# A change to a kernel

A Trainium2 kernel in raw Bass. Each change is traced through the code before it is run; then its result is given, and at the end why.

## The inputs

From the reference program:

~~~python
kernel_name = 'mk_seq_postln_d1_jaxref_r8_7f67aa'
~~~

The reference program's inputs, by name, type and shape:

~~~text
L0_attn_X: float32 [1, 1024, 256]
L0_attn_W_in: float32 [768, 256]
L0_attn_b_in: float32 [768]
L0_attn_W_out: float32 [256, 256]
L0_attn_b_out: float32 [256]
L0_ffn_gate_w: float32 [256, 8]
L0_ffn_fc1_w: float32 [8, 256, 256]
L0_ffn_fc1_b: float32 [8, 256]
L0_ffn_fc2_w: float32 [8, 256, 256]
L0_ffn_fc2_b: float32 [8, 256]
L0_ffn_alpha: float32 [8]
~~~

## The kernel

This version passes the check below. Parts that the changes do not touch are left out, as marked.

~~~python
from contextlib import ExitStack
import numpy as np
import concourse.bass as bass
from concourse import mybir
ALU = mybir.AluOpType
PE, DVE, SP = mybir.EngineType.PE, mybir.EngineType.DVE, mybir.EngineType.SP
BF16 = mybir.dt.bfloat16
I32 = mybir.dt.int32
ACT = mybir.ActivationFunctionType
AX_X = mybir.AxisListType.X
F32 = mybir.dt.float32
F32R = mybir.dt.float32r
P = 128
ROPE_THETA = 10000.0
LN_EPS = 1e-5
NORM_FLOOR = 1e-12
SLOT_TILES = 14
STEPS = 21
# ... lines 19 to 26 stand in the diff
                 columns, tables, expert_w, fc2_b, out, x1_rows, pair_rows):
    _, T, D = x_tok.shape
    S = T * P
    KD = D // P
    E = expert_w.shape[0]
# ... lines 32 to 35 left out
    TS = SLOT_TILES
    RT = ROUTED
    FIRST_ROUTED = T - RT
    assert (D, KD, NH, E, T) == (256, 2, 2, 8, 8)
    with ExitStack() as ctx:
        def sb(name, shape, dt=F32):
            return ctx.enter_context(nc.sbuf_tensor(name, shape, dt))
        def sem(name):
            return ctx.enter_context(nc.semaphore(name))
        ps = ctx.enter_context(nc.psum_tensor("ps", [P, 8, 512], F32))
# ... lines 46 to 53 left out
        ones = sb("ones", [P, P], F32R)
        rtok = sb("rtok", [P, 2, T, HALF])
        rT = sb("rT", [P, 2, S])
# ... lines 57 to 63 stand in the diff
        at = [0]
# ... lines 65 to 73 stand in the diff
        fT_hi = sb("fT_hi", [P, KD, S], F32R)
        fT_lo = sb("fT_lo", [P, KD, S], F32R)
        wkv_hi = sb("wkv_hi", [P, KD, 2 * D], F32R)
# ... lines 77 to 93 left out
        acc = sb("acc", [P, T, D])
# ... lines 95 to 107 left out
        sel = sb("sel", [P, 2, T, E])
        top = sb("top", [P, 2, T])
        which = sb("which", [P, 2, T])
        gap = sb("gap", [P, T])
        th = sb("th", [P, T])
        wt = sb("wt", [P, 2, T])
        alp_of = sb("alp_of", [P, 2 * RT])
        comb0 = sb("comb0", [P, E])
        comb0T = sb("comb0T", [E, P])
# ... lines 117 to 160 stand in the diff
        y0 = sb("y0", [P, 2, D])
        g = sb("g", [P, 2, KD, P])
        w1_now = rT[:].rearrange("p a (b k d) -> p (a b) k d", b=W1_SLOTS // 2, k=KD)
        x1T = early[:, 0:KD * S].rearrange("p (t k c) -> p t k c", t=T, k=KD)
# ... lines 165 to 172 left out
        l_wq, l_wout, l_brow, l_rtok, l_rT, l_cols, l_b2, l_b2_all, l_x, l_bo = (
            sem(f"l_{n}") for n in "wq wout brow rtok rT cols b2 b2_all x bo".split())
        l_wkv = [sem(f"l_wkv{k}") for k in range(KD)]
        l_xT = [sem(f"l_xT{c}") for c in range(4)]
        l_exp, l_tab = sem("l_exp"), sem("l_tab")
        l_pair = [sem(f"l_pair{t}") for t in range(T)]
        stored, x1_stored, scattered = sem("stored"), sem("x1_stored"), sem("scattered")
        x_in = [sem(f"x_in{i}") for i in range(TS)]
        wkv_hi_ok, wkv_lo_ok, xT_hi_ok, xT_lo_ok, wq_hi_ok, wq_lo_ok = (
            sem(n) for n in "wkv_hi_ok wkv_lo_ok xT_hi_ok xT_lo_ok wq_hi_ok wq_lo_ok".split())
        kv_mm, kv_ok, rot_parts, rot_ok, vs_ok, ksq_ok, knorm_ok, kfloor_ok, krec_ok = (
            sem(n) for n in "kv_mm kv_ok rot_parts rot_ok vs_ok ksq_ok knorm_ok kfloor_ok krec_ok".split())
        q_mm, q_raw_ok, qab_ok, q_other_ok, q_rot_ok, q_sum1_ok, q_hi_ok, q_rot_lo0_ok, q_rot_lo1_ok, q_pass_lo_ok = (
            sem(n) for n in "q_mm q_raw_ok qab_ok q_other_ok q_rot_ok q_sum1_ok q_hi_ok q_rot_lo0_ok q_rot_lo1_ok q_pass_lo_ok".split())
# ... lines 187 to 196 stand in the diff
        x0T_ok, comb0_ok, comb0T_mm, comb0T_ok, d_fc1_mm, d_g_ok, d_fc2_mm, d_y_ok, d_sum_ok, pool_sum_ok = (
            sem(n) for n in "x0T_ok comb0_ok comb0T_mm comb0T_ok d_fc1_mm d_g_ok d_fc2_mm d_y_ok d_sum_ok pool_sum_ok".split())
        sum2_ok, stats2_ok, mv2_ok, sd2_ok, rstd2_ok, shift2_ok, out_ok, out_dve_ok = (
            sem(n) for n in "sum2_ok stats2_ok mv2_ok sd2_ok rstd2_ok shift2_ok out_ok out_dve_ok".split())
# ... lines 201 to 204 left out
        def tile(t):
            return slice(t * P, (t + 1) * P)
# ... lines 207 to 209 left out
        def rotary_product(t0, t1, part, c):
            tiles = slice(t0, t1)
            return (pairs((rot_a, rot_b)[part][:, tiles, :])[:, :, c, :],
                    pairs(kv[:, tiles, 0:ROT])[:, :, c if part == 0 else 1 - c, :], rtok[:, part, tiles, :])
        def rotary_sum(t0, t1, c):
            tiles = slice(t0, t1)
            return (pairs(kv[:, tiles, 0:ROT])[:, :, c, :], pairs(rot_a[:, tiles, :])[:, :, c, :],
                    pairs(rot_b[:, tiles, :])[:, :, c, :])
        EVEN, ODD = slice(0, HALF), slice(HALF, ROT)
        Q_BANK = ((4, 5), (0, 1))
# ... lines 220 to 227 stand in the diff
            _, values = nc.values_load_multi_w_load_instructions(row[0:1, s0:s1], engines=[engine], min_val=0, max_val=most,
                                                                 skip_runtime_bounds_check_because=reason)
# ... lines 230 to 236 stand in the diff
        def two(bank, i):
            return ps[:, bank[i % 2], 0:D]
        block = ctx.enter_context(nc.Block())
        @block.sync
        def _(sp):
# ... lines 242 to 260 left out
            sp.dma_start(tab[:], tables).then_inc(l_tab, 16)
            for e in range(E):
                sp.dma_start(wres[:, :, e, :], expert_w[e]).then_inc(l_exp, 16)
            for j in range(T // 2):
                if j < T // 2 - 1:
                    sp.wait_ge(x1_ok, 2 * j + 2)
                else:
                    sp.wait_ge(x1_last_ok, 2)
# ... lines 269 to 276 stand in the diff
                             expert_w[bass.ds(experts[s], 1), :, 0:KD, :].rearrange("e p k d -> p (e k) d"))\
                  .then_inc(w1_in[s % W1_SLOTS], 16)
            sp.wait_ge(scattered, 16 * TS)
            for t in range(FIRST_ROUTED, T):
# ... lines 281 to 292 left out
        def _(pool):
            g_ = nc.gpsimd
            g_.memset(raw(ones[:]), 1.0).then_inc(ones_ok, 1)
            g_.memset(ident[:], 0.0).then_inc(ident0, 1)
# ... lines 297 to 302 stand in the diff
            pool.wait_ge(l_bo, 16)
            g_.tensor_copy(bo_parts[:], bo[:]).then_inc(bo_hi_ok, 1)
            pool.wait_ge(bo_hi_ok, 1)
            g_.tensor_tensor(bo_parts[OUT_LOW:OUT_LOW + 1, :], bo[OUT_LOW:OUT_LOW + 1, :],
                            raw(bo_parts[OUT_LOW:OUT_LOW + 1, :]), ALU.subtract).then_inc(bo_ok, 1)
            pool.wait_ge(bo_ok, 1)
            pool.wait_ge(l_rtok, 16)
            for i, (t0, t1) in enumerate(POOL_ROTATES):
                pool.wait_ge(kv_ok, t1)
                for c in range(2):
                    g_.tensor_tensor(*rotary_product(t0, t1, 0, c), ALU.mult)
                    g_.tensor_tensor(*rotary_product(t0, t1, 1, c), ALU.mult).then_inc(rot_parts, 1)
# ... lines 315 to 317 left out
                g_.tensor_tensor(*rotary_sum(t0, t1, 1), ALU.add).then_inc(rot_ok, 1)
# ... lines 319 to 322 left out
            g_.tensor_tensor(qb[EVEN, 1, :], qT[ODD, half(1)], rT[ODD, 1, half(1)], ALU.mult).then_inc(q_other_ok, 1)
            pool.wait_ge(q_other_ok, 1)
            pool.wait_ge(qab_ok, 5)
            g_.tensor_tensor(qT[:, half(1)], qa[:, 1, :], qb[:, 1, :], ALU.add).then_inc(q_sum1_ok, 1)
# ... lines 327 to 337 stand in the diff
                  .then_inc(x_in[i], 16)
            def scatter(i):
                pool.wait_ge(y_ok, i + E)
                g_.indirect_dma_start(out=pair_rows[:, :],
                                      out_offset=bass.IndirectOffsetOnAxis(ap=scatter_i[:, i:i + 1], axis=0),
                                      in_=y_acc[:, i * D:(i + 1) * D], in_offset=None)\
                  .then_inc(scattered, 16)
            def dense_add(n):
                pool.wait_ge(d_y_ok, n + 1)
                if n >= 1:
# ... lines 348 to 365 stand in the diff
                scatter(i)
            for n in range(DENSE_AHEAD + 1, E + 1):
                dense_add(n)
            for t in POOL_SUMS:
                pool.wait_ge(l_pair[t], 16)
                g_.tensor_tensor(acc[:, t, :], pair(t, 0), pair(t, 1), ALU.add).then_inc(pool_sum_ok, 1)
        @block.scalar
        def _(act):
# ... lines 374 to 410 left out
            def q_raw():
                act.wait_ge(q_mm, 3)
                a.activation(qT[:, half(1)], ps[:, Q_BANK[1][0], :], ACT.Identity,
                             bias=bq[:, 0:1]).then_inc(q_raw_ok, 1)
            def q_pass(n):
                act.wait_ge(q_mm, 2 * n + 2)
                a.activation(gT_hi[:, 1, half(n)], ps[:, Q_BANK[n][1], :], ACT.Identity,
                             bias=bq[:, 1:2]).then_inc(q_hi_ok, 1)
# ... lines 419 to 432 left out
            def root(j):
                act.wait_ge(mv_ok, 2 * j + 2)
                a.activation(sd[:, 2 * j:2 * j + 2], mv[:, 2 * j:2 * j + 2, 1], ACT.Sqrt,
                             bias=eps[:]).then_inc(sd_ok, 1)
# ... lines 437 to 441 left out
            def normalise(j, src, dst, shifts, done):
                act.wait_ge(shifts, j + 1)
                for t in (2 * j, 2 * j + 1):
                    a.activation(dst[:, t, :], src[:, t, :], ACT.Identity, scale=rstd[:, t:t + 1],
                                 bias=shift[:, t:t + 1]).then_inc(done, 1)
# ... lines 447 to 454 left out
            root(3)
            x1_across(4)
# ... lines 457 to 464 stand in the diff
                    act.wait_ge(d_fc2_mm, e - 1 if e <= DENSE_AHEAD + 1 else e)
                for m in range(KD):
                    a.activation(g0[:, e % 2, m, :], two(H_BANK, e)[:, tile(m)], ACT.Gelu,
                                 bias=b1[:, e, m:m + 1]).then_inc(d_g_ok, 1)
            def dense_out(n):
# ... lines 470 to 473 left out
                a.activation(y0[:, n % 2, :], two(Y_BANK, n), ACT.Copy,
                             scale=1.0 if n == DENSE_AHEAD else comb0[:, e:e + 1]).then_inc(d_y_ok, 1)
            def gelu(s):
                act.wait_ge(fc1_mm, s + 1)
                if s >= 2:
# ... lines 479 to 490 stand in the diff
            a.copy(comb0T[:], ps[0:E, COMB_BANK, 0:P]).then_inc(comb0T_ok, 1)
# ... lines 492 to 502 stand in the diff
                    residual(s + 1)
            for e in range(DENSE_AHEAD, E):
# ... lines 505 to 507 left out
            def root2(j):
                act.wait_ge(mv2_ok, 2 * j + 2)
                a.activation(sd[:, 2 * j:2 * j + 2], mv[:, 2 * j:2 * j + 2, 1], ACT.Sqrt,
                             bias=eps[:]).then_inc(sd2_ok, 1)
            def normalise2(j):
                act.wait_ge(shift2_ok, j + 1)
                for t in (2 * j, 2 * j + 1):
                    a.activation(z[:, t, :], acc[:, t, :], ACT.Identity, scale=rstd[:, t:t + 1],
                                 bias=shift[:, t:t + 1]).then_inc(out_ok, 1)
# ... lines 517 to 524 left out
        def _(dve):
# ... lines 526 to 639 left out
            def normalise_last(src, dst, roots, recs, done):
# ... lines 641 to 643 left out
                for t in (T - 2, T - 1):
                    v.tensor_scalar(dst[:, t, :], src[:, t, :], mv[:, t, 0:1], rstd[:, t:t + 1],
                                    ALU.subtract, ALU.mult).then_inc(done, 1)
# ... lines 647 to 649 left out
            steps = [0]
            def step(ins):
                steps[0] += 1
                ins.then_inc(route, 1)
                dve.wait_ge(route, steps[0])
            def per_tile(ap):
                return ap.unsqueeze(2).to_broadcast([P, T, E])
# ... lines 657 to 667 stand in the diff
                step(v.tensor_tensor(sel[:, k, :, :], order_b, per_tile(which[:, k, :]), ALU.is_equal))
            largest(0, lg)
            step(v.scalar_tensor_tensor(out=lg2[:], in0=sel[:, 0, :, :], scalar=MASKED, in1=lg,
                                        op0=ALU.mult, op1=ALU.add))
# ... lines 672 to 788 stand in the diff
                dve.wait_ge(fc2_mm, s + 1)
                at_expert = nc.s_assert_within(s * D - offs[s], 0, (E - 1) * D,
                                               skip_runtime_bounds_check_because="a step's expert is the step less its tile")
                v.tensor_tensor(y_plus[:, s % 2, :], two(Y_BANK, s), b2_all[:, bass.ds(at_expert, D)],
                                ALU.add).then_inc(y_read, 1)
                dve.wait_ge(y_read, s + 1)
                dve.wait_ge(acc0_ok, min(s + 1, TS))
# ... lines 796 to 798 left out
                v.scalar_tensor_tensor(out=part, in0=y_plus[:, s % 2, :], scalar=w_step[:, s:s + 1], in1=part,
                                       op0=ALU.mult, op1=ALU.add).then_inc(y_ok, 1)
# ... lines 801 to 838 left out
        def _(pe):
            def product(dst, terms, opened=False):
                for k, (lh, ll, rh, rl) in enumerate(terms):
                    nc.tensor.matmul(dst, lh, rh, start=k == 0 and not opened, stop=False)
                    nc.tensor.matmul(dst, lh, rl, start=False, stop=False)
                    last = nc.tensor.matmul(dst, ll, rh, start=False, stop=k == len(terms) - 1)
# ... lines 845 to 898 left out
            def gate(t):
# ... lines 900 to 904 left out
                for k in range(KD):
                    last = nc.tensor.matmul(ps[:, LG_BANK, t * E:(t + 1) * E], x1T[:, t, k, :], gw[:, k, :],
# ... lines 907 to 943 left out
            def dense_fc1(e):
                if e >= 2:
                    pe.wait_ge(d_g_ok, 2 * e - 2)
                for m in range(KD):
                    for k in range(KD):
                        last = nc.tensor.matmul(two(H_BANK, e)[:, tile(m)], wres[:, k, e, tile(m)], x0T[:, k, :],
                                                start=k == 0, stop=k == KD - 1)
                last.then_inc(d_fc1_mm, 1)
            def dense_fc2(n):
                if n >= 2:
                    pe.wait_ge(d_y_ok, n - 1)
                if n == DENSE_AHEAD:
                    pe.wait_ge(comb0T_ok, 1)
                    nc.tensor.matmul(two(Y_BANK, n), comb0T[:], b2[:], start=True, stop=True).then_inc(d_fc2_mm, 1)
                    return
                e = dense_expert(n)
                pe.wait_ge(d_g_ok, 2 * e + 2)
                for k in range(KD):
                    last = nc.tensor.matmul(two(Y_BANK, n), g0[:, e % 2, k, :], wres[:, KD + k, e, :],
                                            start=k == 0, stop=k == KD - 1)
                last.then_inc(d_fc2_mm, 1)
            flat = chosen[:].rearrange("p t e -> p (t e)")
            def places():
                pe.wait_ge(earlier_ok, 1)
                pe.wait_ge(all_ones_ok, 2)
# ... lines 969 to 986 stand in the diff
            pe.wait_ge(z_ok, T)
            dense_fc1(0)
            dense_fc1(1)
            dense_fc2(0)
            places()
            dense_fc1(2)
            pe.wait_ge(comb0_ok, 1)
            nc.tensor.transpose(ps[0:E, COMB_BANK, 0:P], comb0[:], ident[:]).then_inc(comb0T_mm, 1)
            dense_fc2(1)
# ... lines 996 to 1013 stand in the diff
                    pe.wait_ge(xs_ok, i - 1)
                for k in range(KD):
                    last = nc.tensor.transpose(two(XS_BANK, i)[:, tile(k)], xg(i)[:, tile(k)], ident[:])
                last.then_inc(xs_mm, 1)
            def weights(blk, s):
                return wres[:, blk, :, :].rearrange("p e d -> p (e d)")[:, bass.ds(e_off[s], D)]
            def fc1(s):
                pe.wait_ge(xs_ok, min(s + 1, TS))
                pe.wait_ge(w1_in[s % W1_SLOTS], 16 * (s // W1_SLOTS + 1))
                if s >= 2:
                    pe.wait_ge(g_ok, 2 * s - 2)
# ... lines 1025 to 1029 left out
                for m in range(KD):
                    for k in range(KD):
                        last = nc.tensor.matmul(two(H_BANK, s)[:, tile(m)], w1_now[:, s % W1_SLOTS, k, tile(m)], x[:, tile(k)],
                                                start=k == 0, stop=k == KD - 1)
                last.then_inc(fc1_mm, 1)
            def fc2(s):
                pe.wait_ge(g_ok, 2 * s + 2)
                if s >= 2:
                    pe.wait_ge(y_read, s - 1)
                else:
                    pe.wait_ge(d_y_ok, DENSE_AHEAD + 1)
                for k in range(KD):
                    last = nc.tensor.matmul(two(Y_BANK, s), g[:, s % 2, k, :], weights(KD + k, s),
                                            start=k == 0, stop=k == KD - 1)
# ... lines 1044 to 1055 stand in the diff
                if s + 2 < TS:
                    x_across(s + 2)
                if s >= 1:
                    fc2(s - 1)
            pe.wait_ge(g_ok, 2 * STEPS)
            pe.wait_ge(y_read, STEPS)
# ... lines 1062 to 1064 left out
def kernel(**inputs):
# ... lines 1066 to 1069 left out
    S, D = x.shape
    T, KD, ROT = S // P, D // P, D // 2
# ... lines 1072 to 1085 left out
    E = a["ffn_gate_w"].shape[1]
    experts = np.concatenate([a["ffn_fc1_w"].reshape(E, KD, P, D), a["ffn_fc2_w"].reshape(E, KD, P, D)],
                             axis=1).transpose(0, 2, 1, 3)
    columns = np.concatenate([
        blocks(b_in[:D, None]).reshape(P, -1),
        blocks(a["ffn_gate_w"]).reshape(P, -1),
        a["ffn_fc1_b"].reshape(E, KD, P).transpose(2, 0, 1).reshape(P, -1),
# ... lines 1093 to 1111 stand in the diff
        "x_t": blocks(x.T),
        "w_kv_t": blocks(w_in[D:].T),
        "w_q_t": blocks(w_in[:D].T),
# ... lines 1115 to 1136 left out
~~~

## The check

Each version is built for the chip and then run in the instruction-level simulator with its race detector on. The run must end, and the outputs must be finite and agree with the reference within bounds. A version can fail by a data race, a semaphore race, a deadlock, NaN or inf, wrong values, a read of memory that it has not written, or a refusal by the build. The simulator fills memory that was never written with NaN and refuses most reads of bytes that still belong to an earlier tile.

## Change 1, to the kernel above

~~~diff
--- before.py
+++ after.py
@@ -19,8 +19,9 @@
 W1_SLOTS = 4
 ROUTED = 7
 DENSE_BEHIND = 1
-GATHERED_FIRST = 4
+GATHERED_FIRST = 3
 OUT_LOW = 32
+HOT_GROUPS = ((0, 8), (8, 14))
 MASKED = -3.0e38
 WARM_LOADS = 11
 def layer_kernel(nc, x_tok, x_t, w_kv_t, w_q_t, w_out_t, b_rows, b_out, rope_tok, rope_t,
@@ -57,7 +58,8 @@
         cols = sb("cols", [P, columns.shape[1]])
         bq = cols[:, 0:KD]
         gw = cols[:, KD:KD + KD * E].rearrange("p (k e) -> p k e", k=KD)
-        b1 = cols[:, KD + KD * E:KD + 2 * KD * E].rearrange("p (e k) -> p e k", k=KD)
+        b1_flat = cols[:, KD + KD * E:KD + 2 * KD * E]
+        b1 = b1_flat.rearrange("p (e k) -> p e k", k=KD)
         alp = cols[:, KD + 2 * KD * E:KD + 2 * KD * E + E]
         order = cols[:, KD + 2 * KD * E + E:KD + 2 * KD * E + 2 * E]
         tab = sb("tab", [P, tables.shape[1]])
@@ -65,9 +67,8 @@
         def table(n):
             at[0] += n
             return tab[:, at[0] - n:at[0]]
-        before_me, lane, tile_start, tile_no, choice_no = table(P), table(P), table(TS), table(2 * RT), table(2 * RT)
         base_mask = table(E * E).rearrange("p (e f) -> p e f", e=E)
-        own_lane, step_no, expert_no = table(1), table(STEPS), table(E)
+        step_end = table(STEPS * (E - 1)).rearrange("p (s e) -> p s e", s=STEPS)
         wres = sb("wres", [P, 4, E, D])
         b2 = sb("b2", [E, D])
         b2_all = sb("b2_all", [P, E * D])
@@ -117,44 +118,40 @@
         earlier = sb("earlier", [P, P], BF16)
         all_ones = sb("all_ones", [P, P], BF16)
         chosen = sb("chosen", [P, RT + 1, E], BF16)
+        chosen_sum = sb("chosen_sum", [P, E])
         base_part = sb("base_part", [P, E, E])
-        base = sb("base", [P, E])
-        place = sb("place", [P, RT, E])
+        base = sb("base", [P, E], BF16)
         place_of = sb("place_of", [P, 2 * RT, E])
         slot_i = sb("slot_i", [P, 2 * RT], I32)
         lane_i = sb("lane_i", [P, 2 * RT], I32)
-        lane_of = sb("lane_of", [P, 2 * RT])
-        tile_of = sb("tile_of", [P, 2 * RT])
-        tile_hot = sb("tile_hot", [P, 2 * RT, TS])
-        lane_hot = sb("lane_hot", [P, 2 * RT, P], BF16)
-        ids = sb("ids", [P, 2 * RT, 3], BF16)
+        lane_of = sb("lane_of", [P, 2 * RT], BF16)
+        tile_of = sb("tile_of", [P, 2 * RT], BF16)
+        step_of = sb("step_of", [P, 2 * RT], BF16)
+        lane_key = sb("lane_key", [P, P, HOT_GROUPS[0][1]], BF16)
+        tile_key = sb("tile_key", [P, TS, 2 * RT], BF16)
+        step_key = sb("step_key", [P, STEPS, 2 * RT], BF16)
+        tile_hot = sb("tile_hot", [P, TS, 2 * RT], BF16)
+        step_hot = sb("step_hot", [P, STEPS, 2 * RT], BF16)
+        lane_hot = [sb(f"lane_hot{n}", [P, P, i1 - i0], BF16) for n, (i0, i1) in enumerate(HOT_GROUPS)]
+        ids = sb("ids", [P, 2, 2 * RT], BF16)
+        tile_id = sb("tile_id", [P, 2, TS, 2 * RT], BF16)
+        alp_sel = sb("alp_sel", [P, 2 * RT, E])
         w_of = sb("w_of", [P, 2 * RT])
         w_rest = sb("w_rest", [P, 2, 2 * RT])
-        w_parts = sb("w_parts", [P, 2 * RT, 3], BF16)
-        tile_id = sb("tile_id", [P, 2 * RT, 3, TS], BF16)
-        tile_w = sb("tile_w", [P, 2 * RT, 3, TS], BF16)
+        w_parts = sb("w_parts", [P, 3, 2 * RT], BF16)
+        step_w = sb("step_w", [P, 3, STEPS, 2 * RT], BF16)
         scatter_i = sb("scatter_i", [P, TS], I32)
-        slot_lane = sb("slot_lane", [P, TS])
         gather_i = sb("gather_i", [P, TS], I32)
+        choice_i = sb("choice_i", [P, TS], I32)
         first = sb("first", [P, TS])
-        w_slot = sb("w_slot", [P, 2, TS])
-        start_i = sb("start_i", [P, E], I32)
-        start_s = sb("start_s", [P, E], I32)
-        start = sb("start", [P, E])
         passed = sb("passed", [P, STEPS, E - 1])
         eps_s = sb("eps_s", [P, STEPS])
         w_off = sb("w_off", [P, STEPS], I32)
         e_no = sb("e_no", [P, STEPS], I32)
-        tau_s = sb("tau_s", [P, STEPS])
+        b_off = sb("b_off", [P, STEPS], I32)
         y_off = sb("y_off", [P, STEPS], I32)
-        pos_s = sb("pos_s", [P, STEPS])
-        own_e = sb("own_e", [P, STEPS])
-        mask_s = sb("mask_s", [P, STEPS])
-        tau_hot = sb("tau_hot", [P, STEPS, TS])
+        step_at = sb("step_at", [P, STEPS])
         w_step = sb("w_step", [P, STEPS])
-        eps_hot = sb("eps_hot", [P, STEPS, E])
-        b1_part = sb("b1_part", [P, STEPS, KD, E])
-        b1_step = sb("b1_step", [P, STEPS, KD])
         y_plus = sb("y_plus", [P, 2, D])
         x0T = sb("x0T", [P, KD, P])
         g0 = sb("g0", [P, 2, KD, P])
@@ -187,10 +184,10 @@
         a_mm, acol_ok, wo_hi_ok, wo_lo_ok = (sem(n) for n in "a_mm acol_ok wo_hi_ok wo_lo_ok".split())
         o_mm, ones_ok, bo_hi_ok, bo_ok, z_ok, stats_ok, mv_ok, sd_ok, rstd_ok, shift_ok, x1_ok, x1_last_ok, x1T_mm, x1T_ok, x1T_odd_ok = (
             sem(n) for n in "o_mm ones_ok bo_hi_ok bo_ok z_ok stats_ok mv_ok sd_ok rstd_ok shift_ok x1_ok x1_last_ok x1T_mm x1T_ok x1T_odd_ok".split())
-        ident0, ident_ok, const_ok, all_ones_ok, earlier_ok, ids_ok = (
-            sem(n) for n in "ident0 ident_ok const_ok all_ones_ok earlier_ok ids_ok".split())
-        lg_mm, route, gap_ok, th_ok, chosen_ok, pos_mm, tile_id_ok, hot_ok, inv_mm, idx_ok, scatter_ok, tile_w_ok, w_mm, first_ok, plan, w_off_ok, y_off_ok, w_side, b1_ok, w_step_ok, e_no_ok = (
-            sem(n) for n in "lg_mm route gap_ok th_ok chosen_ok pos_mm tile_id_ok hot_ok inv_mm idx_ok scatter_ok tile_w_ok w_mm first_ok plan w_off_ok y_off_ok w_side b1_ok w_step_ok e_no_ok".split())
+        ident0, ident_ok, const_ok, all_ones_ok, earlier_ok = (
+            sem(n) for n in "ident0 ident_ok const_ok all_ones_ok earlier_ok".split())
+        lg_mm, route, gap_ok, th_ok, wt_ok, alp_sel_ok, alp_of_ok, chosen_ok, base_ok, pos_mm, keys_ok, tile_id_ok, hot_ok, inv_mm, idx_ok, scatter_ok, w_parts_ok, step_w_ok, w_mm, first_ok, w_off_ok, y_off_ok, w_side, b_off_ok, w_step_ok, e_no_ok = (
+            sem(n) for n in "lg_mm route gap_ok th_ok wt_ok alp_sel_ok alp_of_ok chosen_ok base_ok pos_mm keys_ok tile_id_ok hot_ok inv_mm idx_ok scatter_ok w_parts_ok step_w_ok w_mm first_ok w_off_ok y_off_ok w_side b_off_ok w_step_ok e_no_ok".split())
         xs_mm, xs_ok, fc1_mm, g_ok, fc2_mm, acc0_ok, y_read, y_ok = (
             sem(n) for n in "xs_mm xs_ok fc1_mm g_ok fc2_mm acc0_ok y_read y_ok".split())
         w1_in = [sem(f"w1_in{i}") for i in range(W1_SLOTS)]
@@ -220,8 +217,8 @@
         X1T_BANK = (2, 3, 0, 2, 3, 0, 2, 3)
         LG_BANK, POS_BANK, INV_BANK = 1, 4, 1
         COMB_BANK = 2
-        INV_AT, W_AT = 128, 128
-        W_BANK = POS_BANK
+        INV_AT, W_AT = 128, 256
+        W_BANK = INV_BANK
         def x1T_before(t):
             return (t + 1) // 2, t // 2
         def loaded(engine, row, most, reason, s0=0, s1=STEPS):
@@ -230,7 +227,6 @@
             return list(values)
         XS_BANK, H_BANK, Y_BANK = (0, 2), (3, 6), (5, 7)
         POOL_SUMS = (2, 4, 6)
-        HOT_GROUPS = ((0, 4), (4, 8), (8, 12), (12, 14))
         DENSE_AHEAD = E - DENSE_BEHIND
         def dense_expert(n):
             return n if n < DENSE_AHEAD else n - 1
@@ -269,8 +265,10 @@
                 sp.dma_start(x1_rows.rearrange("(p t) d -> p t d", t=T)[:, 2 * j:2 * j + 2, :],
                              x1[:, 2 * j:2 * j + 2, :]).then_inc(x1_stored, 16)
             sp.wait_ge(e_no_ok, 1)
-            experts = loaded(SP, e_no, E - 1, "counts of E - 1 comparisons")
+            experts = loaded(SP, e_no, E - 1, "counts of E - 1 comparisons", 0, W1_SLOTS)
             for s in range(STEPS):
+                if s == W1_SLOTS:
+                    experts += loaded(SP, e_no, E - 1, "counts of E - 1 comparisons", W1_SLOTS, STEPS)
                 if s >= W1_SLOTS:
                     sp.wait_ge(fc1_mm, s - W1_SLOTS + 1)
                 sp.dma_start(w1_now[:, s % W1_SLOTS, :, :],
@@ -297,6 +295,21 @@
             g_.memset(eps[:], LN_EPS).then_inc(const_ok, 1)
             g_.memset(all_ones[:], 1.0).then_inc(all_ones_ok, 1)
             g_.memset(chosen[:, RT, :], 0.0).then_inc(all_ones_ok, 1)
+            g_.iota(lane_key[:], pattern=[[1, P], [0, HOT_GROUPS[0][1]]], base=0, channel_multiplier=0,
+                    allow_small_or_imprecise_dtypes=True).then_inc(keys_ok, 1)
+            g_.iota(tile_key[:], pattern=[[P, TS], [0, 2 * RT]], base=0, channel_multiplier=0,
+                    allow_small_or_imprecise_dtypes=True).then_inc(keys_ok, 1)
+            g_.iota(step_key[:], pattern=[[1, STEPS], [0, 2 * RT]], base=-E, channel_multiplier=0,
+                    allow_small_or_imprecise_dtypes=True).then_inc(keys_ok, 1)
+            g_.iota(ids[:, 0, :], pattern=[[0, 2 * RT]], base=0, channel_multiplier=2 * T,
+                    allow_small_or_imprecise_dtypes=True).then_inc(keys_ok, 1)
+            g_.iota(ids[:, 1, :].rearrange("p (k t) -> p k t", k=2), pattern=[[1, 2], [2, RT]], base=2 * FIRST_ROUTED,
+                    channel_multiplier=0, allow_small_or_imprecise_dtypes=True).then_inc(keys_ok, 1)
+            g_.iota(step_at[:], pattern=[[D, STEPS]], base=0, channel_multiplier=0,
+                    allow_small_or_imprecise_dtypes=True).then_inc(keys_ok, 1)
+            pool.wait_ge(all_ones_ok, 1)
+            g_.affine_select(out=earlier[:], in_=all_ones[:], compare_op=ALU.is_gt, fill=0.0, base=0,
+                            pattern=[[1, P]], channel_multiplier=-1).then_inc(earlier_ok, 1)
             pool.wait_ge(ident0, 1)
             g_.affine_select(out=ident[:], in_=ident[:], compare_op=ALU.not_equal, fill=1.0, base=0,
                             pattern=[[-1, P]], channel_multiplier=1).then_inc(ident_ok, 1)
@@ -327,11 +340,6 @@
             pool.wait_ge(q_hi_ok, 4)
             g_.tensor_tensor(gT_lo[:, 0, half(1)], qT[:, half(1)], raw(gT_hi[:, 0, half(1)]),
                             ALU.subtract).then_inc(q_rot_lo1_ok, 1)
-            pool.wait_ge(l_tab, 16)
-            g_.tensor_copy(earlier[:], before_me).then_inc(earlier_ok, 1)
-            g_.tensor_copy(ids[:, :, 0], own_lane.to_broadcast([P, 2 * RT])).then_inc(ids_ok, 1)
-            g_.tensor_copy(ids[:, :, 1], tile_no).then_inc(ids_ok, 1)
-            g_.tensor_copy(ids[:, :, 2], choice_no).then_inc(ids_ok, 1)
             def gather(i):
                 g_.indirect_dma_start(out=xg(i), out_offset=None, in_=x1_rows[:, :],
                                       in_offset=bass.IndirectOffsetOnAxis(ap=gather_i[:, i:i + 1], axis=0))\
@@ -348,18 +356,39 @@
                     pool.wait_ge(d_sum_ok, n)
                 g_.tensor_tensor(acc[:, 0, :], x1[:, 0, :] if n == 0 else acc[:, 0, :], y0[:, n % 2, :],
                                  ALU.add).then_inc(d_sum_ok, 1)
+            sides = [0]
+            def w_side_of(ins):
+                sides[0] += 1
+                ins.then_inc(w_side, 1)
+                pool.wait_ge(w_side, sides[0])
+            routed = slice(FIRST_ROUTED, T)
+            pool.wait_ge(l_cols, 16)
+            pool.wait_ge(chosen_ok, 1)
+            g_.tensor_tensor(alp_sel[:].rearrange("p (k t) e -> p k t e", k=2), sel[:, :, routed, :],
+                             alp.unsqueeze(1).unsqueeze(1).to_broadcast([P, 2, RT, E]), ALU.mult).then_inc(alp_sel_ok, 1)
+            pool.wait_ge(wt_ok, 1)
+            pool.wait_ge(alp_of_ok, 1)
+            w_side_of(g_.tensor_tensor(w_of[:].rearrange("p (k t) -> p k t", k=2), wt[:, :, routed],
+                                       alp_of[:].rearrange("p (k t) -> p k t", k=2), ALU.mult))
+            w_side_of(g_.tensor_copy(w_parts[:, 0, :], w_of[:]))
+            w_side_of(g_.tensor_tensor(w_rest[:, 0, :], w_of[:], w_parts[:, 0, :], ALU.subtract))
+            w_side_of(g_.tensor_copy(w_parts[:, 1, :], w_rest[:, 0, :]))
+            w_side_of(g_.tensor_tensor(w_rest[:, 1, :], w_rest[:, 0, :], w_parts[:, 1, :], ALU.subtract))
+            g_.tensor_copy(w_parts[:, 2, :], w_rest[:, 1, :]).then_inc(w_parts_ok, 1)
             pool.wait_ge(x1_ok, 1)
-            for n in range(4):
-                dense_add(n)
-            pool.wait_ge(ids_ok, 3)
+            dense_add(0)
+            dense_add(1)
             pool.wait_ge(x1_stored, 16 * (T // 2))
             pool.wait_ge(idx_ok, 1)
             for i in range(GATHERED_FIRST):
                 gather(i)
-            for n in range(4, DENSE_AHEAD + 1):
-                dense_add(n)
+                if i >= 1:
+                    dense_add(i + 1)
             for i in range(GATHERED_FIRST, TS):
-                pool.wait_ge(xs_ok, i - GATHERED_FIRST + 2)
+                if i <= DENSE_AHEAD:
+                    dense_add(i)
+                if i >= GATHERED_FIRST + 2:
+                    pool.wait_ge(xs_ok, i - GATHERED_FIRST)
                 gather(i)
             pool.wait_ge(scatter_ok, 1)
             for i in range(TS):
@@ -457,8 +486,6 @@
             a.copy(x0T[:], x1T[:, 0, :, :]).then_inc(x0T_ok, 1)
             x1_across(6)
             a.activation(table_unused[:, 0:1], eps[:], ACT.Gelu)
-            act.wait_ge(gap_ok, 1)
-            a.activation(th[:], gap[:], ACT.Tanh, scale=0.5).then_inc(th_ok, 1)
             def dense_gelu(e):
                 act.wait_ge(d_fc1_mm, e + 1)
                 if e >= 2:
@@ -479,12 +506,14 @@
                     act.wait_ge(fc2_mm, s - 1)
                 for m in range(KD):
                     a.activation(g[:, s % 2, m, :], two(H_BANK, s)[:, tile(m)], ACT.Gelu,
-                                 bias=b1_step[:, s, m:m + 1]).then_inc(g_ok, 1)
+                                 bias=b1_flat[:, m:m + KD * (E - 1) + 1][:, bass.ds(b1_at[s], 1)]).then_inc(g_ok, 1)
             def residual(i):
                 act.wait_ge(x_in[i], 16)
                 a.activation(y_acc[:, i * D:(i + 1) * D], xg(i), ACT.Copy, scale=first[:, i:i + 1]).then_inc(acc0_ok, 1)
             dense_gelu(0)
             dense_gelu(1)
+            act.wait_ge(gap_ok, 1)
+            a.activation(th[:], gap[:], ACT.Tanh, scale=0.5).then_inc(th_ok, 1)
             act.wait_ge(comb0_ok, 1)
             dense_out(0)
             act.wait_ge(comb0T_mm, 1)
@@ -492,11 +521,12 @@
             for e in range(2, DENSE_AHEAD):
                 dense_gelu(e)
                 dense_out(e - 1)
+            act.wait_ge(b_off_ok, 1)
+            b1_at = loaded(mybir.EngineType.Activation, b_off, KD * (E - 1), "counts of E - 1 comparisons")
             dense_out(DENSE_AHEAD - 1)
             dense_out(DENSE_AHEAD)
             act.wait_ge(first_ok, 1)
             residual(0)
-            act.wait_ge(b1_ok, 1)
             for s in range(STEPS):
                 gelu(s)
                 if s + 1 < TS:
@@ -657,11 +687,13 @@
             routed = slice(FIRST_ROUTED, T)
             order_b = order.unsqueeze(1).to_broadcast([P, T, E])
             lg = ps[:, LG_BANK, 0:T * E].rearrange("p (t e) -> p t e", t=T)
-            pos = ps[:, POS_BANK, 0:RT * E].rearrange("p (t e) -> p t e", t=RT)
-            count = ps[:, POS_BANK, RT * E:(RT + 1) * E]
+            place = ps[:, POS_BANK, 0:RT * E]
+            begins = ps[:, POS_BANK, RT * E + 1:(RT + 1) * E]
             dve.wait_ge(lg_mm, T)
             def largest(k, src):
                 step(v.reduce_max(top[:, k, :], src, axis=AX_X))
+                if k == 1:
+                    v.tensor_tensor(gap[:], top[:, 0, :], top[:, 1, :], ALU.subtract).then_inc(gap_ok, 1)
                 step(v.tensor_tensor(hit[:], src, per_tile(top[:, k, :]), ALU.is_equal))
                 step(v.tensor_tensor(hit[:], hit[:], order_b, ALU.mult))
                 step(v.reduce_max(which[:, k, :], hit[:], axis=AX_X))
@@ -672,117 +704,72 @@
             largest(1, lg2[:])
             dve.wait_ge(all_ones_ok, 2)
             v.tensor_tensor(chosen[:, 0:RT, :], sel[:, 0, routed, :], sel[:, 1, routed, :], ALU.add).then_inc(chosen_ok, 1)
-            v.tensor_tensor(gap[:], top[:, 0, :], top[:, 1, :], ALU.subtract).then_inc(gap_ok, 1)
+            step(v.tensor_reduce(chosen_sum[:], sel[:, :, routed, :].rearrange("p k t e -> p e k t"),
+                                 axis=mybir.AxisListType.XY, op=ALU.add))
+            dve.wait_ge(l_tab, 16)
+            step(v.tensor_tensor(base_part[:], chosen_sum[:].unsqueeze(1).to_broadcast([P, E, E]), base_mask, ALU.mult))
+            with nc.allow_low_precision(reason="a token's counts stay below 15, exact in bfloat16"):
+                v.reduce_sum(base[:], base_part[:], axis=AX_X).then_inc(base_ok, 1)
             dve.wait_ge(th_ok, 1)
             v.tensor_scalar(wt[:, 0, :], th[:], 0.5, 0.5, ALU.mult, ALU.add)
-            step(v.tensor_scalar(wt[:, 1, :], th[:], -0.5, 0.5, ALU.mult, ALU.add))
+            v.tensor_scalar(wt[:, 1, :], th[:], -0.5, 0.5, ALU.mult, ALU.add).then_inc(wt_ok, 1)
+            dve.wait_ge(wt_ok, 1)
             step(v.tensor_scalar(comb0[:], sel[:, 0, 0, :], wt[:, 0, 0:1], None, ALU.mult))
             step(v.scalar_tensor_tensor(out=comb0[:], in0=sel[:, 1, 0, :], scalar=wt[:, 1, 0:1], in1=comb0[:],
                                         op0=ALU.mult, op1=ALU.add))
             v.tensor_tensor(comb0[:], comb0[:], alp, ALU.mult).then_inc(comb0_ok, 1)
-            dve.wait_ge(l_tab, 16)
+            dve.wait_ge(alp_sel_ok, 1)
+            v.reduce_sum(alp_of[:], alp_sel[:], axis=AX_X).then_inc(alp_of_ok, 1)
             dve.wait_ge(pos_mm, 1)
-            step(v.tensor_tensor(base_part[:], count.unsqueeze(1).to_broadcast([P, E, E]), base_mask, ALU.mult))
-            step(v.reduce_sum(base[:], base_part[:], axis=AX_X))
-            step(v.tensor_tensor(place[:], pos, base[:].unsqueeze(1).to_broadcast([P, RT, E]), ALU.add))
             step(v.tensor_tensor(place_of[:].rearrange("p (k t) e -> p k (t e)", k=2),
                                  sel[:, :, routed, :].rearrange("p k t e -> p k (t e)"),
-                                 place[:].rearrange("p t e -> p (t e)").unsqueeze(1).to_broadcast([P, 2, RT * E]),
-                                 ALU.mult))
-            step(v.reduce_sum(lane_of[:], place_of[:], axis=AX_X))
-            step(v.tensor_copy(slot_i[:], lane_of[:]))
+                                 place.unsqueeze(1).to_broadcast([P, 2, RT * E]), ALU.mult))
+            with nc.allow_low_precision(reason="a whole number below 2^11 and zeros"):
+                step(v.reduce_sum(slot_i[:], place_of[:], axis=AX_X))
             step(v.tensor_scalar(lane_i[:], slot_i[:], P - 1, None, ALU.bitwise_and))
             v.tensor_copy(lane_of[:], lane_i[:])
             step(v.tensor_tensor(tile_of[:], slot_i[:], lane_i[:], ALU.subtract))
-            wide = [P, 2 * RT, TS]
-            step(v.tensor_tensor(tile_hot[:], tile_start.unsqueeze(1).to_broadcast(wide),
-                                 tile_of[:].unsqueeze(2).to_broadcast(wide), ALU.is_equal))
-            dve.wait_ge(ids_ok, 3)
-            for i0, i1 in HOT_GROUPS:
+            dve.wait_ge(keys_ok, 6)
+            step(v.tensor_tensor(tile_hot[:], tile_key[:], tile_of[:].unsqueeze(1).to_broadcast([P, TS, 2 * RT]), ALU.is_equal))
+            v.tensor_tensor(tile_id[:], tile_hot[:].unsqueeze(1).to_broadcast([P, 2, TS, 2 * RT]),
+                            ids[:].unsqueeze(2).to_broadcast([P, 2, TS, 2 * RT]), ALU.mult).then_inc(tile_id_ok, 1)
+            for hot, (i0, i1) in zip(lane_hot, HOT_GROUPS):
                 n = i1 - i0
-                v.tensor_tensor(tile_id[:, i0:i1, :, :], tile_hot[:, i0:i1, :].unsqueeze(2).to_broadcast([P, n, 3, TS]),
-                                ids[:, i0:i1, :].unsqueeze(3).to_broadcast([P, n, 3, TS]), ALU.mult).then_inc(tile_id_ok, 1)
-                v.tensor_tensor(lane_hot[:, i0:i1, :], lane.unsqueeze(1).to_broadcast([P, n, P]),
-                                lane_of[:, i0:i1].unsqueeze(2).to_broadcast([P, n, P]),
+                v.tensor_tensor(hot[:], lane_key[:, :, 0:n], lane_of[:, i0:i1].unsqueeze(1).to_broadcast([P, P, n]),
                                 ALU.is_equal).then_inc(hot_ok, 1)
-            step(v.tensor_tensor(place_of[:].rearrange("p (k t) e -> p k t e", k=2), sel[:, :, routed, :],
-                                 alp.unsqueeze(1).unsqueeze(1).to_broadcast([P, 2, RT, E]), ALU.mult))
-            v.reduce_sum(alp_of[:], place_of[:], axis=AX_X).then_inc(w_side, 1)
+            step(v.scalar_tensor_tensor(out=step_of[:].rearrange("p (k t) -> p k t", k=2),
+                                        in0=tile_of[:].rearrange("p (k t) -> p k t", k=2), scalar=1.0 / P,
+                                        in1=which[:, :, routed], op0=ALU.mult, op1=ALU.subtract))
+            step(v.tensor_tensor(step_hot[:], step_key[:], step_of[:].unsqueeze(1).to_broadcast([P, STEPS, 2 * RT]), ALU.is_equal))
             dve.wait_ge(inv_mm, 1)
-            lane_ps, tile_ps, choice_ps = (ps[:, INV_BANK, INV_AT + c * TS:INV_AT + (c + 1) * TS] for c in range(3))
-            v.tensor_scalar(slot_lane[:], lane_ps, float(T), None, ALU.mult).then_inc(route, 1)
-            steps[0] += 1
-            dve.wait_ge(route, steps[0])
-            v.tensor_tensor(gather_i[:], slot_lane[:], tile_ps, ALU.add).then_inc(idx_ok, 1)
-            planned = [0]
-            def plan_step(ins):
-                planned[0] += 1
-                ins.then_inc(plan, 1)
-                dve.wait_ge(plan, planned[0])
-            def by_expert(ap):
-                return ap.unsqueeze(2).to_broadcast([P, STEPS, E - 1])
-            plan_step(v.tensor_scalar(start_i[:], base[:], float(TS * P - 1), None, ALU.min))
-            plan_step(v.tensor_scalar(start_s[:], start_i[:], 7, None, ALU.logical_shift_right))
-            plan_step(v.tensor_copy(start[:], start_s[:]))
-            plan_step(v.tensor_tensor(start[:], start[:], expert_no, ALU.add))
-            plan_step(v.tensor_tensor(passed[:], by_expert(step_no),
-                                      start[:, 1:E].unsqueeze(1).to_broadcast([P, STEPS, E - 1]), ALU.is_ge))
-            plan_step(v.reduce_sum(eps_s[:], passed[:], axis=AX_X))
+            with nc.allow_low_precision(reason="whole numbers below 2^11"):
+                v.reduce_sum(scatter_i[:], ps[:, INV_BANK, INV_AT:INV_AT + 2 * TS].rearrange("p (c j) -> p j c", c=2),
+                             axis=AX_X).then_inc(scatter_ok, 1)
+            dve.wait_ge(scatter_ok, 1)
+            v.tensor_scalar(gather_i[:], scatter_i[:], 1, None, ALU.logical_shift_right).then_inc(idx_ok, 1)
+            dve.wait_ge(w_parts_ok, 1)
+            v.tensor_tensor(step_w[:], step_hot[:].unsqueeze(1).to_broadcast([P, 3, STEPS, 2 * RT]),
+                            w_parts[:].unsqueeze(2).to_broadcast([P, 3, STEPS, 2 * RT]), ALU.mult).then_inc(step_w_ok, 1)
+            step(v.tensor_tensor(passed[:], step_end, begins.unsqueeze(1).to_broadcast([P, STEPS, E - 1]), ALU.is_gt))
+            step(v.reduce_sum(eps_s[:], passed[:], axis=AX_X))
             v.tensor_copy(e_no[:], eps_s[:]).then_inc(e_no_ok, 1)
             v.tensor_scalar(w_off[:], eps_s[:], float(D), None, ALU.mult).then_inc(w_off_ok, 1)
-            plan_step(v.tensor_tensor(tau_s[:], step_no, eps_s[:], ALU.subtract))
-            v.tensor_scalar(y_off[:], tau_s[:], float(D), None, ALU.mult).then_inc(y_off_ok, 1)
-            v.tensor_scalar(first[:], choice_ps, -1.0, 1.0, ALU.mult, ALU.add).then_inc(first_ok, 1)
-            dve.wait_ge(idx_ok, 1)
-            v.scalar_tensor_tensor(out=scatter_i[:], in0=gather_i[:], scalar=2.0, in1=choice_ps,
-                                   op0=ALU.mult, op1=ALU.add).then_inc(scatter_ok, 1)
-            sides = [1]
-            def w_step_of(ins):
-                sides[0] += 1
-                ins.then_inc(w_side, 1)
-                dve.wait_ge(w_side, sides[0])
-            dve.wait_ge(w_side, 1)
-            w_step_of(v.tensor_tensor(w_of[:].rearrange("p (k t) -> p k t", k=2), wt[:, :, routed],
-                                      alp_of[:].rearrange("p (k t) -> p k t", k=2), ALU.mult))
-            w_step_of(v.tensor_copy(w_parts[:, :, 0], w_of[:]))
-            w_step_of(v.tensor_tensor(w_rest[:, 0, :], w_of[:], w_parts[:, :, 0], ALU.subtract))
-            w_step_of(v.tensor_copy(w_parts[:, :, 1], w_rest[:, 0, :]))
-            w_step_of(v.tensor_tensor(w_rest[:, 1, :], w_rest[:, 0, :], w_parts[:, :, 1], ALU.subtract))
-            w_step_of(v.tensor_copy(w_parts[:, :, 2], w_rest[:, 1, :]))
-            v.tensor_tensor(tile_w[:], tile_hot[:].unsqueeze(2).to_broadcast([P, 2 * RT, 3, TS]),
-                            w_parts[:].unsqueeze(3).to_broadcast([P, 2 * RT, 3, TS]), ALU.mult).then_inc(tile_w_ok, 1)
+            v.tensor_scalar(b_off[:], eps_s[:], float(KD), None, ALU.mult).then_inc(b_off_ok, 1)
+            v.scalar_tensor_tensor(out=y_off[:], in0=eps_s[:], scalar=float(-D), in1=step_at[:],
+                                   op0=ALU.mult, op1=ALU.add).then_inc(y_off_ok, 1)
+            step(v.tensor_scalar(choice_i[:], scatter_i[:], 1, None, ALU.bitwise_and))
+            v.tensor_scalar(first[:], choice_i[:], -1.0, 1.0, ALU.mult, ALU.add).then_inc(first_ok, 1)
             def x_evict(i):
                 dve.wait_ge(xs_mm, i + 1)
                 v.tensor_copy(xs[:, i * D:(i + 1) * D], two(XS_BANK, i)).then_inc(xs_ok, 1)
-            x_evict(0)
-            plan_step(v.tensor_tensor(eps_hot[:], eps_s[:].unsqueeze(2).to_broadcast([P, STEPS, E]),
-                                      expert_no.unsqueeze(1).to_broadcast([P, STEPS, E]), ALU.is_equal))
-            plan_step(v.tensor_tensor(b1_part[:], eps_hot[:].unsqueeze(2).to_broadcast([P, STEPS, KD, E]),
-                                      b1.rearrange("p e k -> p k e").unsqueeze(1).to_broadcast([P, STEPS, KD, E]),
-                                      ALU.mult))
-            v.reduce_sum(b1_step[:], b1_part[:], axis=AX_X).then_inc(b1_ok, 1)
-            x_evict(1)
-            dve.wait_ge(w_mm, 1)
-            w_high, w_mid, w_low = (ps[:, W_BANK, W_AT + c * TS:W_AT + (c + 1) * TS] for c in range(3))
-            plan_step(v.tensor_copy(w_slot[:, 0, :], w_high))
-            plan_step(v.tensor_tensor(w_slot[:, 1, :], w_slot[:, 0, :], w_mid, ALU.add))
-            plan_step(v.tensor_tensor(w_slot[:, 0, :], w_slot[:, 1, :], w_low, ALU.add))
-            plan_step(v.scalar_tensor_tensor(out=pos_s[:], in0=tau_s[:], scalar=float(P), in1=own_lane.to_broadcast([P, STEPS]),
-                                             op0=ALU.mult, op1=ALU.add))
-            plan_step(v.tensor_tensor(passed[:], by_expert(pos_s[:]),
-                                      base[:, 1:E].unsqueeze(1).to_broadcast([P, STEPS, E - 1]), ALU.is_ge))
-            plan_step(v.reduce_sum(own_e[:], passed[:], axis=AX_X))
-            plan_step(v.tensor_tensor(mask_s[:], own_e[:], eps_s[:], ALU.is_equal))
-            plan_step(v.scalar_tensor_tensor(out=tau_hot[:], in0=tile_start.unsqueeze(1).to_broadcast([P, STEPS, TS]),
-                                             scalar=1.0 / P, in1=tau_s[:].unsqueeze(2).to_broadcast([P, STEPS, TS]),
-                                             op0=ALU.mult, op1=ALU.is_equal))
-            plan_step(v.tensor_tensor(tau_hot[:], tau_hot[:], w_slot[:, 0, :].unsqueeze(1).to_broadcast([P, STEPS, TS]),
-                                      ALU.mult))
-            plan_step(v.reduce_sum(w_step[:], tau_hot[:], axis=AX_X))
-            v.tensor_tensor(w_step[:], w_step[:], mask_s[:], ALU.mult).then_inc(w_step_ok, 1)
-            x_evict(2)
             dve.wait_ge(y_off_ok, 1)
             offs = loaded(DVE, y_off, (TS - 1) * D, "step less counts of experts begun, capped at the last tile")
+            dve.wait_ge(w_mm, 1)
+            v.reduce_sum(w_step[:], ps[:, W_BANK, W_AT:W_AT + 3 * STEPS].rearrange("p (c s) -> p s c", c=3),
+                         axis=AX_X).then_inc(w_step_ok, 1)
+            x_evict(0)
+            x_evict(1)
+            x_evict(2)
             dve.wait_ge(w_step_ok, 1)
             dve.wait_ge(l_b2_all, 16)
             def y_add(s):
@@ -969,18 +956,30 @@
                 pe.wait_ge(z_ok, T)
                 pe.wait_ge(chosen_ok, 1)
                 nc.tensor.matmul(ps[:, POS_BANK, 0:(RT + 1) * E], earlier[:], flat, start=True, stop=False)
-                for back in range(1, RT + 1):
-                    last = nc.tensor.matmul(ps[:, POS_BANK, back * E:(RT + 1) * E], all_ones[:], flat[:, 0:(RT + 1 - back) * E],
-                                            start=False, stop=back == RT)
-                last.then_inc(pos_mm, 1)
+                for back in range(1, RT):
+                    nc.tensor.matmul(ps[:, POS_BANK, back * E:RT * E], all_ones[:], flat[:, 0:(RT - back) * E],
+                                     start=False, stop=False)
+                pe.wait_ge(base_ok, 1)
+                nc.tensor.matmul(ps[:, POS_BANK, 0:(RT + 1) * E].rearrange("p (t e) -> p t e", e=E), all_ones[:],
+                                 base[:].unsqueeze(1).to_broadcast([P, RT + 1, E]), start=False, stop=True).then_inc(pos_mm, 1)
+            def pair_lane(i):
+                group = 0 if i < HOT_GROUPS[0][1] else 1
+                return lane_hot[group][:, :, i - HOT_GROUPS[group][0]]
             def inverted(group):
-                pe.wait_ge(tile_id_ok, group + 1)
+                pe.wait_ge(tile_id_ok, 1)
                 pe.wait_ge(hot_ok, group + 1)
                 for i in range(*HOT_GROUPS[group]):
-                    last = nc.tensor.matmul(ps[:, INV_BANK, INV_AT:INV_AT + 3 * TS], lane_hot[:, i, :],
-                                            tile_id[:, i, :, :].rearrange("p a j -> p (a j)"),
+                    last = nc.tensor.matmul(ps[:, INV_BANK, INV_AT:INV_AT + 2 * TS], pair_lane(i),
+                                            tile_id[:, :, :, i].rearrange("p c j -> p (c j)"),
                                             start=i == 0, stop=i == 2 * RT - 1)
                 return last
+            def step_weights():
+                pe.wait_ge(step_w_ok, 1)
+                for i in range(2 * RT):
+                    last = nc.tensor.matmul(ps[:, W_BANK, W_AT:W_AT + 3 * STEPS], pair_lane(i),
+                                            step_w[:, :, :, i].rearrange("p c s -> p (c s)"),
+                                            start=i == 0, stop=i == 2 * RT - 1)
+                last.then_inc(w_mm, 1)
             pe.wait_ge(l_exp, 16 * E)
             pe.wait_ge(l_b2, 16)
             pe.wait_ge(x0T_ok, 1)
@@ -996,18 +995,18 @@
             dense_fc1(3)
             dense_fc2(2)
             inverted(0)
-            inverted(1)
+            inverted(1).then_inc(inv_mm, 1)
             dense_fc1(4)
-            inverted(2)
-            inverted(3).then_inc(inv_mm, 1)
             dense_fc2(3)
-            for e in range(5, DENSE_AHEAD):
-                dense_fc1(e)
-                dense_fc2(e - 1)
-            dense_fc2(DENSE_AHEAD - 1)
-            dense_fc2(DENSE_AHEAD)
+            step_weights()
+            dense_fc1(5)
+            dense_fc2(4)
             pe.wait_ge(w_off_ok, 1)
             e_off = loaded(PE, w_off, (E - 1) * D, "counts of E - 1 comparisons")
+            dense_fc1(6)
+            dense_fc2(5)
+            dense_fc2(6)
+            dense_fc2(DENSE_AHEAD)
             def x_across(i):
                 pe.wait_ge(x_in[i], 16)
                 if i >= 2:
@@ -1044,12 +1043,6 @@
                 last.then_inc(fc2_mm, 1)
             x_across(0)
             x_across(1)
-            pe.wait_ge(tile_w_ok, 1)
-            for i in range(2 * RT):
-                last = nc.tensor.matmul(ps[:, W_BANK, W_AT:W_AT + 3 * TS], lane_hot[:, i, :],
-                                        tile_w[:, i, :, :].rearrange("p a j -> p (a j)"),
-                                        start=i == 0, stop=i == 2 * RT - 1)
-            last.then_inc(w_mm, 1)
             for s in range(STEPS + 1):
                 if s < STEPS:
                     fc1(s)
@@ -1093,19 +1086,13 @@
         np.broadcast_to(a["ffn_alpha"], (P, E)),
         np.broadcast_to(np.arange(E, 0, -1, dtype=np.float32), (P, E)),
     ], axis=1)
-    lanes, tiles = np.arange(P, dtype=np.float32), np.arange(T, dtype=np.float32)
+    steps, later = np.arange(STEPS, dtype=np.float32), np.arange(1, E, dtype=np.float32)
+    on = steps[:, None] - later[None, :] + 1
     def everywhere(row):
         return np.broadcast_to(np.asarray(row, dtype=np.float32).reshape(-1), (P, np.size(row)))
     tables = np.concatenate([
-        (lanes[:, None] < lanes[None, :]).astype(np.float32),
-        everywhere(lanes),
-        everywhere(np.arange(SLOT_TILES) * P),
-        everywhere(np.tile(tiles[T - ROUTED:], 2)),
-        everywhere(np.repeat(np.arange(2), ROUTED)),
         everywhere(np.arange(E)[None, :] < np.arange(E)[:, None]),
-        lanes[:, None],
-        everywhere(np.arange(STEPS)),
-        everywhere(np.arange(E)),
+        everywhere(np.where(on >= SLOT_TILES, 2 * S + 1, P * on)),
     ], axis=1)
     arrays = {
         "x_tok": x.reshape(T, P, D).transpose(1, 0, 2),
~~~

### Trace

1. The diff, hunk by hunk.
 - Constants: `GATHERED_FIRST` 4 to 3; `HOT_GROUPS` becomes ((0, 8), (8, 14)).
 - `b1_flat` is named; the table shrinks to `base_mask` and `step_end`.
 - Buffers: bf16 keys, hots, ids, `tile_id`, `step_w`; `base` in bf16; `b_off`, `step_at`; plan buffers removed.
 - Semaphores: `plan`, `ids_ok`, `tile_w_ok`, `b1_ok` go; `wt_ok`, `alp_sel_ok`, `alp_of_ok`, `base_ok`, `keys_ok`, `w_parts_ok`, `step_w_ok`, `b_off_ok` come.
 - PSUM: `W_BANK` is now bank 1, columns from 256.
 - SP: experts loaded in two parts.
 - Pool: iotas, `affine_select` for `earlier`, the weight split, a new order of `dense_add` and `gather`.
 - ACT: tanh moved, gelu bias at a register offset.
 - DVE: routing rewritten. PE: places, inversion and step weights rewritten.
 - Host: new tables.

2. Host tables against device. `table(E*E)` takes 64 columns and `table(STEPS*(E-1))` takes 147, in the host's concat order. For s and expert e the entry is 128*(s-e+1), or 2049 once s-e+1 is at least 14. The test `step_end > begins` equals s-e >= floor(base/128), with the cap at tile 13 kept since base is at most 1792. At s=20 all seven pass, so tau is 13. This agrees with the old plan.

3. `places`. The first matmul covers 64 columns with start, tile offsets add into columns up to 56, and the base matmul adds over all 64. `base` per token sums to at most 14, exact in bf16. Column group 7 sees the zeroed `chosen[:, RT]`, so it holds base alone, and `begins` (columns 57 to 63) is the start of experts 1 to 7. `base_ok` comes from DVE before its wait on `th_ok`, so PE does not need tanh to get there.

4. Keys. `keys_ok` receives six increments, from `lane_key`, `tile_key`, `step_key`, two `ids` rows and `step_at`; DVE waits for 6. `ids` row 0 is 16p, at most 2032, exact in bf16; row 1 is 2t+k from 2 to 15. The sum is 2*(8p+t)+k, and `gather_i` is its shift by 1, which matches `"(p t) d"`. `which` holds 8-e, so `step_of` is tile+e-8 and `step_key` is s-8; they match. `earlier` keeps j-p > 0, the old table.

5. Does bank 1 collide? The Trainium skill's PSUM page says that two engines on one bank and quadrant collide whatever the columns. PE's `inverted` waits `tile_id_ok`, after DVE's last read of `lg`. DVE reads the inverted columns for `scatter_i` after `inv_mm`; `step_weights` waits `step_w_ok`, which DVE raises after `scatter_ok`. Choices now come from `scatter_i` in SBUF. The next DVE read waits `w_mm`. W columns 256 to 318 fit. No collision.

6. Does moving tanh make a cycle? ACT needs `dense_gelu(1)`, hence `dense_fc1(1)`, which PE issues before `places` and before its wait on `comb0_ok`. DVE then gets `th_ok`, makes `comb0`, and waits `alp_sel_ok`, which Pool raises after `chosen_ok`. Pool waits `wt_ok` and `alp_of_ok`, both given by DVE before `pos_mm`. The chain has no loop.

7. The gelu bias: `b1_flat[:, m:m+15]` with offset 2e from 0 to 14 selects column m+2e, the (e k) layout. In bounds. The Trainium skill allows per-partition pointer biases but does not say whether this one may have a register offset; that stays open.

8. Pool's dense sums, run by hand. Before the gathers: `dense_add(0)`, `dense_add(1)`. In the first loop with `GATHERED_FIRST` 3:
 - i=0: gather(0);
 - i=1: gather(1), `dense_add(i + 1)` = dense_add(2);
 - i=2: gather(2), dense_add(3).

 In the second loop, `for i in range(GATHERED_FIRST, TS)` with `if i <= DENSE_AHEAD: dense_add(i)`:
 - i=3: dense_add(3), gather(3);
 - i=4: dense_add(4);
 - and so on to i=7: dense_add(7).

 Last, `range(DENSE_AHEAD + 1, E + 1)` gives dense_add(8). Is 3 really visited twice? The order is 0, 1, 2, 3, 3, 4, 5, 6, 7, 8: ten adds for nine terms. The old loops gave 0 to 3, 4 to 7, then 8: nine. So the repeat is new.

9. Values of the repeat. Each call does `acc[:, 0, :] + y0[:, n % 2, :]`. The second dense_add(3) adds slot 1 again, so output tile 0 gets expert 3's share twice, or whatever slot 1 then holds.

10. Ordering of the repeat. `dense_add` waits `d_y_ok` >= n+1 and `d_sum_ok` >= n, and increments `d_sum_ok` by 1. The first dense_add(3) raises the count from 3 to 4. The second waits only for 3, already met before the first has finished, yet it reads the `acc` that the first writes. dense_add(4) waits for 4, which the first dense_add(3) supplies, not the second whose sum it reads. From there every wait is one short: dense_add(8) waits 8, which dense_add(6) supplies. The Trainium skill's GPSIMD page says that consecutive Pool instructions do not synchronise the cores; here each core reads only its own partitions, so that warning alone does not make bytes stale, but no semaphore orders the pair.

11. Across engines. ACT's `dense_out(n)` writes `y0[:, n % 2, :]`. `dense_out(5)` writes slot 1, which the second dense_add(3) reads. Its guard is in left-out lines; a guard that counts sums of nine terms would take 4, which the first dense_add(3) meets, leaving the second read free against the write. Likewise a reader of `acc[:, 0, :]` that waits for nine sums would go when dense_add(7) ends, with dense_add(8) still to write. Those waits are not printed, but the diff changes none of them, and ten increments cannot agree with nine terms.

12. Does it hang? `d_sum_ok` only runs ahead, so no wait starves. `gather(i)` from i=5 waits `xs_ok` >= i-3, at i=5 that is 2, and x_evict(0) and (1) need only gathers 0 and 1. It proceeds.

13. Remaining places. `w_side` increments and waits stay all on Pool. SP's second load at s=4 follows `e_no_ok`. The strided operands merge: `tile_id` stride 196 = 14*14.

14. Forecast. The certain fault is the repeated `dense_add(3)`. It yields a wrong tile 0 on every schedule, but the same repeat shifts the counting of `d_sum_ok`, so accesses to `acc` and `y0` lose their order, and the race detector meets that during the run, before outputs are compared. A data race is the likelier first report, wrong values the alternative.

Verdict before the run: it fails with a data race (chance of passing: 3 in 100).

### Result

The version failed with a data race.

~~~text
RaceCondition: Single-core race (core 0)
READ(acc) without proper synchronization with prior op WRITE(acc) which is Pool instruction #61, but this READ is only synchronized with Pool instructions through #59.
Prior Instruction I-378 :  PL TensorTensor wait:S[d_sum_ok]>=3 out=[dt.float32@acc_set:[[2048, 128], [1, 256]]] in=[dt.float32@acc_set:[[2048, 128], [1, 256]], dt.float32@y0_set+256:[[512, 128], [1, 256]]] op=AluOpType.add  update:S[d_sum_ok]++1
Current Instruction I-381 :  PL TensorTensor wait:S[d_sum_ok]>=3 out=[dt.float32@acc_set:[[2048, 128], [1, 256]]] in=[dt.float32@acc_set:[[2048, 128], [1, 256]], dt.float32@y0_set+256:[[512, 128], [1, 256]]] op=AluOpType.add  update:S[d_sum_ok]++1
~~~

## Trying a fix

Steps 8 and 10 found it: I-378 and I-381 are the two `dense_add(3)` calls, both waiting `d_sum_ok` >= 3 and reading `y0_set+256`, slot 1. The second needs Pool #61 but is synchronized only through #59. The second loop must begin at term 4.

~~~diff
--- before.py
+++ after.py
@@ -386,6 +386,6 @@
                     dense_add(i + 1)
             for i in range(GATHERED_FIRST, TS):
-                if i <= DENSE_AHEAD:
-                    dense_add(i)
+                if i < DENSE_AHEAD:
+                    dense_add(i + 1)
                 if i >= GATHERED_FIRST + 2:
                     pool.wait_ge(xs_ok, i - GATHERED_FIRST)
~~~

The adds now run 0, 1, 2, 3, then 4 to 7 at i = 3 to 6, then 8: nine calls, so each wait for n follows the preceding sum. Before `gather(5)` waits for `xs_ok`, seven sums exist, which should release the dense work on ACT and PE. The main risk is a second fault behind the race, such as the register-offset bias or a gather guard resting on left-out buffers. Chance of passing: 87 in 100.

The patched version passed the check.

The run confirms that the patched order 0 to 8, each sum once, passes the race detector and the output check; the patched version was not run on a chip. The patch cures the fault and adds no wait. It keeps the spreading of sums among the gathers and `GATHERED_FIRST = 3`. The forecast's remark that seven sums "should release the dense work" rests partly on left-out guards.

## Why change 1 failed

The rule behind the message: a read on Pool of bytes that an earlier Pool instruction wrote needs a wait, direct or through other waits, that cannot be met before that writer has completed, or an explicit drain on Pool between the two. Before the change the loops issued each n from 0 to 8 once, so `d_sum_ok` >= n always named the sum just before.

A chip would likely be harmed too, by the code's arithmetic: where the second `dense_add(3)` reads the finished sum, `y0` slot 1 goes into `acc[:, 0, :]` one time too many (not run).

The trace in hindsight. The verdict was right: the run failed with a data race. Step 8 decided it by running the three loops, and step 10 named the very wait that both instructions in the message carry. Recounted, ten increments stand against nine terms, and dense_add(8) would indeed be released by dense_add(6).

Step 14 goes too far with "on every schedule": had the second dense_add(3) read `acc` before the write of the first landed, with slot 1 unchanged, both would have written the same sum and the term would count once; step 9 makes the same assumption. In step 13, "stay" is wrong: the diff moves the `w_side` increments and waits, which in the printed lines were all on DVE, to Pool. In step 12, "need only gathers 0 and 1" is too little: PE issues `x_across(0)` after `dense_fc2(DENSE_AHEAD)`, which waits for `d_y_ok` >= 6, and DVE issues `x_evict(0)` after its wait for `w_mm`.

Step 11 rested on guards in left-out lines, and the message reports no such pair. Step 7 left the register-offset bias open; the patched version keeps it and passes in the simulator, which settles nothing about the chip. Steps 9 and 11 followed from the same repeat, so the patched version has neither the doubled term nor the shifted count.

To carry over. When an accumulation is split over several loops with differing index offsets, list the argument of every call across the loop joins. A repeated index in a scheme that waits for `d_sum_ok` >= n both repeats a term and leaves the second call waiting for a count already reached.
